# A change to a kernel

A Trainium2 kernel in Tile. Each change is traced through the code before it is run; then its result is given, and at the end why.

## The reference

~~~python
import numpy as np
import jax
import jax.numpy as jnp
def _softmax(x, axis=-1):
    return jax.nn.softmax(x, axis=axis)
def _gelu(x):
    return jax.nn.gelu(x, approximate=True)
def _silu(x):
    return jax.nn.silu(x)
def _sigmoid(x):
    return jax.nn.sigmoid(x)
def _layernorm(x, axis=-1, eps=1e-05):
    m = jnp.mean(x, axis=axis, keepdims=True)
    v = jnp.var(x, axis=axis, keepdims=True)
    return (x - m) / jnp.sqrt(v + eps)
def _scatter_add(tgt, idx, src, axis=0):
    return tgt.at[idx].add(src)
def _segment_sum(src, seg, n):
    return jax.ops.segment_sum(src, seg, n)
kernel_name = 'mk_macaron_d1_jaxref_r8_2745a8'
def setup_inputs(seed: int=0):
    np.random.seed(seed)
    _w = jnp.asarray
    def _L0_attn_setup():
        import jax, jax.numpy as jnp
        import numpy as np
        import math
        HIDDEN = 256
        NUM_HEADS = 16
        HEAD_SIZE = HIDDEN // NUM_HEADS
        BATCH = 2
        SEQ = 256
        key = jax.random.key(seed)
        k_x, k_wq, k_bq, k_wo, k_bo = jax.random.split(key, 5)
        scale_in = 1.0 / math.sqrt(HIDDEN)
        return {'x': jax.random.normal(k_x, (BATCH, SEQ, HIDDEN), dtype=jnp.float32), 'Wqkv': jax.random.normal(k_wq, (HIDDEN, 3 * HIDDEN), dtype=jnp.float32) * scale_in, 'bqkv': jax.random.normal(k_bq, (3 * HIDDEN,), dtype=jnp.float32) * 0.01, 'Wo': jax.random.normal(k_wo, (HIDDEN, HIDDEN), dtype=jnp.float32) * scale_in, 'bo': jax.random.normal(k_bo, (HIDDEN,), dtype=jnp.float32) * 0.01}
    _L0_attn_in = _L0_attn_setup()
    def _L0_ffn_setup():
        import jax, jax.numpy as jnp
        import numpy as np
        HIDDEN = 256
        N_EXPERTS = 8
        N_SHARED = 2
        TOP_K = 2
        MOE_FF = 176
        SHARED_FF = N_SHARED * MOE_FF
        SCALE = 2.5
        BATCH, SEQ = (2, 128)
        key = jax.random.key(seed)
        ks = jax.random.split(key, 8)
        s = 0.02
        return {'hidden_states': jax.random.normal(ks[0], (BATCH, SEQ, HIDDEN), jnp.float32), 'gate_w': jax.random.normal(ks[1], (N_EXPERTS, HIDDEN), jnp.float32) * s, 'shared_wg': jax.random.normal(ks[2], (SHARED_FF, HIDDEN), jnp.float32) * s, 'shared_wu': jax.random.normal(ks[3], (SHARED_FF, HIDDEN), jnp.float32) * s, 'shared_wd': jax.random.normal(ks[4], (HIDDEN, SHARED_FF), jnp.float32) * s, 'exp_wg': jax.random.normal(ks[5], (N_EXPERTS, MOE_FF, HIDDEN), jnp.float32) * s, 'exp_wu': jax.random.normal(ks[6], (N_EXPERTS, MOE_FF, HIDDEN), jnp.float32) * s, 'exp_wd': jax.random.normal(ks[7], (N_EXPERTS, HIDDEN, MOE_FF), jnp.float32) * s}
    _L0_ffn_in = _L0_ffn_setup()
    _d = {'L0_attn_x': _L0_attn_in['x'], 'L0_attn_Wqkv': _L0_attn_in['Wqkv'], 'L0_attn_bqkv': _L0_attn_in['bqkv'], 'L0_attn_Wo': _L0_attn_in['Wo'], 'L0_attn_bo': _L0_attn_in['bo'], 'L0_ffn_gate_w': _L0_ffn_in['gate_w'], 'L0_ffn_shared_wg': _L0_ffn_in['shared_wg'], 'L0_ffn_shared_wu': _L0_ffn_in['shared_wu'], 'L0_ffn_shared_wd': _L0_ffn_in['shared_wd'], 'L0_ffn_exp_wg': _L0_ffn_in['exp_wg'], 'L0_ffn_exp_wu': _L0_ffn_in['exp_wu'], 'L0_ffn_exp_wd': _L0_ffn_in['exp_wd']}
    _x0 = _d['L0_attn_x']
    _d['L0_attn_x'] = jax.random.normal(jax.random.fold_in(jax.random.key(seed), 1), (4, 512, 256), dtype=_x0.dtype)
    del _x0
    return _d
def reference(L0_attn_x, L0_attn_Wqkv, L0_attn_bqkv, L0_attn_Wo, L0_attn_bo, L0_ffn_gate_w, L0_ffn_shared_wg, L0_ffn_shared_wu, L0_ffn_shared_wd, L0_ffn_exp_wg, L0_ffn_exp_wu, L0_ffn_exp_wd):
    def _L0_attn_ref(x, Wqkv, bqkv, Wo, bo):
        import jax, jax.numpy as jnp
        import numpy as np
        import math
        HIDDEN = 256
        NUM_HEADS = 16
        HEAD_SIZE = HIDDEN // NUM_HEADS
        BATCH = 2
        SEQ = 256
        b, s, _ = x.shape
        kqv = x @ Wqkv + bqkv
        kqv = kqv.reshape(b, s, 3, NUM_HEADS, HEAD_SIZE)
        q = kqv[:, :, 0]
        k = kqv[:, :, 1]
        v = kqv[:, :, 2]
        scores = jnp.einsum('bsnh,btnh->bnst', k, q) / math.sqrt(HEAD_SIZE)
        ones = jnp.ones_like(scores)
        scores = jnp.triu(scores) + -10000.0 * jnp.tril(ones, k=-1)
        attn = jax.nn.softmax(scores, axis=2)
        out = jnp.einsum('bnkq,bknh->bqnh', attn, v)
        out = out.reshape(b, s, NUM_HEADS * HEAD_SIZE)
        return out @ Wo + bo
    def _L0_ffn_ref(hidden_states, gate_w, shared_wg, shared_wu, shared_wd, exp_wg, exp_wu, exp_wd):
        import jax, jax.numpy as jnp
        import numpy as np
        HIDDEN = 256
        N_EXPERTS = 8
        N_SHARED = 2
        TOP_K = 2
        MOE_FF = 176
        SHARED_FF = N_SHARED * MOE_FF
        SCALE = 2.5
        BATCH, SEQ = (2, 128)
        B, S, D = hidden_states.shape
        T = B * S
        xf = hidden_states.reshape(T, D)
        scores = jax.nn.sigmoid(xf @ gate_w.T)
        topk_w, topk_idx = jax.lax.top_k(scores, TOP_K)
        topk_w = topk_w / (topk_w.sum(axis=-1, keepdims=True) + 1e-20)
        topk_w = topk_w * SCALE
        shared_out = jax.nn.silu(xf @ shared_wg.T) * (xf @ shared_wu.T) @ shared_wd.T
        h = jax.nn.silu(jnp.einsum('td,efd->etf', xf, exp_wg)) * jnp.einsum('td,efd->etf', xf, exp_wu)
        all_out = jnp.einsum('etf,edf->etd', h, exp_wd)
        picked = all_out[topk_idx, jnp.arange(T)[:, None]]
        routed_out = (topk_w[..., None] * picked).sum(axis=1)
        return (shared_out + routed_out).reshape(B, S, D)
    x = L0_attn_x
    x = x + 0.5 * _L0_ffn_ref(_layernorm(x, axis=-1), L0_ffn_gate_w, L0_ffn_shared_wg, L0_ffn_shared_wu, L0_ffn_shared_wd, L0_ffn_exp_wg, L0_ffn_exp_wu, L0_ffn_exp_wd)
    x = x + _L0_attn_ref(_layernorm(x, axis=-1), L0_attn_Wqkv, L0_attn_bqkv, L0_attn_Wo, L0_attn_bo)
    x = x + 0.5 * _L0_ffn_ref(_layernorm(x, axis=-1), L0_ffn_gate_w, L0_ffn_shared_wg, L0_ffn_shared_wu, L0_ffn_shared_wd, L0_ffn_exp_wg, L0_ffn_exp_wu, L0_ffn_exp_wd)
    return x
_drawn_inputs = setup_inputs
def setup_inputs(seed=0):
    import zlib
    import numpy as np
    out = dict(_drawn_inputs(seed))
    spreads = {}
    factors = {'L0_attn_bqkv': 4.878,
     'L0_attn_bo': 5.872,
     'L0_ffn_gate_w': 8.569,
     'L0_ffn_shared_wg': 2.893,
     'L0_ffn_shared_wu': 2.862,
     'L0_ffn_shared_wd': 2.857,
     'L0_ffn_exp_wg': 2.721,
     'L0_ffn_exp_wu': 2.692,
     'L0_ffn_exp_wd': 2.679}
    for name, (base, spread) in spreads.items():
        noise = np.random.default_rng([zlib.crc32(name.encode()), seed]).standard_normal(out[name].shape)
        drawn = base * np.exp(spread * noise) if base else spread * noise
        out[name] = jnp.asarray(drawn.astype(out[name].dtype))
    for name, factor in factors.items():
        out[name] = (out[name] * factor).astype(out[name].dtype)
    return out
~~~

## The kernel

This version passes the check below. Parts that the changes do not touch are left out, as marked.

~~~python
from contextlib import ExitStack
import concourse.bass as bass
import concourse.tile as tile
from concourse import mybir
from concourse.masks import make_causal_mask, make_identity, make_lower_triangular
from concourse._compat import with_exitstack
F32 = mybir.dt.float32
I32 = mybir.dt.int32
U32 = mybir.dt.uint32
PE = mybir.EngineType.PE
SP = mybir.EngineType.SP
AF = mybir.ActivationFunctionType
ALU = mybir.AluOpType
AX = mybir.AxisListType
PSUM = bass.MemoryType.PSUM
DRAM = bass.MemoryType.DRAM
P = 128
B = 4
S = 512
D = 256
NT = S // P
KD = D // P
H = 16
HD = 16
NG = 4
NH = 2
E = 8
FE = 176
FS = 352
NC = 3
G2 = 2 * FE
FR = FE - P
HP = P // 2
T = B * S
W = D + 16
ROWS = T + P
PADROW = E * ROWS
GROUPS = [range(B), range(B - 1), range(B - 1, B)]
FIRST, MOST, LAST = range(3)
NBS = [len(bs) * S * 2 // P + E - 1 for bs in GROUPS]
NB = max(NBS)
EPS = 1e-5
SCALE = 2.5
MASKED = -10000.0
DROP = -1e30
BIG = 3e38
def rows_of(c):
    return min(P, FS - c * P)
@with_exitstack
def macaron(ctx: ExitStack, tc: tile.TileContext, x_in, wqkv_in, bqkv_in, wo_in, bo_in, gate_in,
            swg_in, swu_in, swd_in, egu_in, ewd_in, out):
    nc = tc.nc
    const = ctx.enter_context(tc.tile_pool(name="const", bufs=1))
    work = ctx.enter_context(tc.tile_pool(name="work", bufs=2))
    dram = ctx.enter_context(tc.tile_pool(name="dram", bufs=1, space=DRAM))
    ps = ctx.enter_context(tc.tile_pool(name="ps", bufs=2, space=PSUM))
    ctx.enter_context(tc.manual_schedule())
    def bank(name, tag, bufs=3):
        return ps.tile([P, S], F32, tag=tag, name=name, bufs=bufs)
    def dense(name):
        return bank(name, "dense", 2)
    xs = [const.tile([P, NT, D], F32, name=f"x{b}") for b in range(B)]
    def load_x(b, eng):
        eng.dma_start(out=xs[b], in_=x_in[b].rearrange("(n p) d -> p n d", p=P))
    gw = const.tile([P, KD, E], F32, name="gw")
    wsg = const.tile([P, KD, FS], F32, name="wsg")
    wsu = const.tile([P, KD, FS], F32, name="wsu")
    wsd = const.tile([P, NC, D], F32, name="wsd")
    wgu = const.tile([P, KD, E * G2], F32, name="wgu")
    wd = const.tile([P, 2, E * D], F32, name="wd")
    wqkv = const.tile([P, KD, 3 * D], F32, name="wqkv")
    wo = const.tile([P, KD, D], F32, name="wo")
    bv = const.tile([P, D], F32, name="bv")
    bo = const.tile([P, D], F32, name="bo")
    bqk = const.tile([P, 2, NH], F32, name="bqk")
# ... lines 76 to 84 left out
    for lo in (0, E * G2 // 2):
# ... lines 86 to 95 left out
    ident = const.tile([P, P], F32, name="ident")
    make_identity(nc, ident)
    power = const.tile([P, NT], F32, name="power")
    nc.vector.memset(power, -0.5)
    desc = const.tile([P, E], F32, name="desc")
    for e in range(E):
        nc.vector.memset(desc[:, e:e + 1], float(E - e))
    triangle = const.tile([P, S], F32, name="triangle")
    nc.gpsimd.memset(triangle, 0.0)
    make_causal_mask(nc, triangle[:, S - P:S], mask_val=DROP)
    later = const.tile([P, P], F32, name="later")
    make_lower_triangular(nc, later, val=1.0, diag=False)
    ones = const.tile([P, P], F32, name="ones")
    nc.gpsimd.memset(ones, 1.0)
    nfloor = const.tile([P, NT], F32, name="nfloor")
# ... lines 111 to 115 left out
    def numbers(pool, name, pattern, base=0, channel=0):
        t = pool.tile([P] + [n for _, n in pattern], F32, name=name)
        nc.gpsimd.iota(t, pattern=pattern, base=base, channel_multiplier=channel,
                       allow_small_or_imprecise_dtypes=True)
        return t
# ... lines 121 to 125 left out
    blank = const.tile([P, W], F32, name="blank")
# ... lines 127 to 130 left out
    ticked = const.tile([1, 1], F32, name="ticked")
    warm = const.tile([P, 1], F32, name="warm")
    nc.scalar.activation(warm, ones[:, 0:1], AF.Exp)
    dispatched, returned = {}, {}
    for g in range(len(GROUPS)):
        dispatched[g] = dram.tile([PADROW + P, W], F32, name=f"dispatched{g}")
        returned[g] = dram.tile([2 * T, D], F32, name=f"returned{g}")
    va = const.tile([P, NT, H, 32], F32, name="va")
    spread = [const.tile([P, NT, 4, 32], F32, name=f"spread{v}") for v in range(2)]
    own = const.tile([P, 2], F32, name="own")
    extra = const.tile([P, 2], F32, name="extra")
    qscale = const.tile([P, 2], F32, name="qscale")
    qbias = const.tile([P, 2, NH], F32, name="qbias")
    kbias = const.tile([P, 2, NH], F32, name="kbias")
    def blanks():
        nc.gpsimd.memset(va, 0.0)
        nc.gpsimd.memset(va[:, :, :, 0:1], 1.0)
        for v in range(2):
            nc.gpsimd.memset(spread[v], 0.0)
    def constants():
        blocks = ident.rearrange("p (r c) -> p r c", c=32)
        for v in range(2):
            nc.vector.tensor_reduce(own[:, v:v + 1], blocks[:, :, 16 * v:16 * v + 16], AX.XY, ALU.add)
            at0 = 16 * (1 - v)
            nc.vector.tensor_reduce(extra[:, v:v + 1], blocks[:, :, at0:at0 + 1], AX.XY, ALU.add)
        nc.vector.tensor_scalar(qscale, extra, -0.25, 0.25, ALU.mult, ALU.add)
        for v in range(2):
            nc.vector.tensor_scalar(qbias[:, v], bqk[:, 0], qscale[:, v:v + 1], None, ALU.mult)
            nc.vector.tensor_scalar(
                kbias[:, v], bqk[:, 1], own[:, v:v + 1], extra[:, v:v + 1], ALU.mult, ALU.add
            )
    stats, roots, shifts, normed = {}, {}, {}, {}
    def measure(b, tiles=range(NT)):
        if tiles[0] == 0:
            stats[b] = work.tile([P, NT, 2], F32, tag="mv", name="mv", bufs=4)
        for t in tiles:
            st = work.tile([P, 6], F32, tag="st", name="st", bufs=4)
            nc.vector.bn_stats(st, xs[b][:, t, :])
            nc.vector.bn_aggr(stats[b][:, t, :], st)
    def root(b):
        rs = work.tile([P, NT], F32, tag="rs", name="rs", bufs=4)
        nc.gpsimd.tensor_scalar(rs, stats[b][:, :, 1], EPS, None, ALU.add)
        nc.gpsimd.tensor_tensor(rs, rs, power, ALU.pow)
        roots[b] = rs
    def offset(b):
        shift = work.tile([P, NT], F32, tag="nmr", name="nmr", bufs=4)
        nc.vector.scalar_tensor_tensor(shift, stats[b][:, :, 0], -1.0, roots[b], ALU.mult, ALU.mult)
        shifts[b] = shift
    def scale(b, tiles=range(NT), pool=None):
        if tiles[0] == 0:
            normed[b] = (pool or work).tile([P, NT, W], F32, tag="xn", name="xn", bufs=4 if pool else 2)
        for t in tiles:
            nc.scalar.activation(
                normed[b][:, t, 0:D], xs[b][:, t, :], AF.Identity,
                bias=shifts[b][:, t:t + 1], scale=roots[b][:, t:t + 1],
            )
    def transposed(src, k, dst):
        pt = dense("pt")
        for t in range(NT):
            nc.tensor.transpose(pt[:, t * P:(t + 1) * P], src[:, t, k * P:(k + 1) * P], ident)
        nc.scalar.copy(dst[:, k, :], pt)
# ... lines 192 to 194 left out
    SYNC = mybir.DependencyInfo(mybir.DependencyClass.Sync, mybir.DependencyReason.DATA)
    def apart(group, members, ins):
        tc.declare_no_dep(ins, group=group, reason="distinct rows")
        tc.add_to_no_dep_group(group, ins)
        members.append(ins)
    def tick():
        nc.gpsimd.memset(ticked, 0.0)
    def after(ins, others):
        for o in others:
            tc.add_manual_dep(ins, o.name, SYNC, reason="rows written through indices")
    def small(tag, shape=(P, NT, E), pool=None):
        if pool:
            return pool.tile(list(shape), F32, tag=f"{tag}w", name=tag)
        return work.tile(list(shape), F32, tag=tag, name=tag)
    def over(v, n):
        return v.unsqueeze(2).to_broadcast([P, n, E])
    def logits(bs, b, half):
        if b == bs[0] and half == 0:
            pl = dense("pl")[:, 0:len(bs) * NT * E]
            tops[bs] = {"pl": pl.rearrange("p (t e) -> p t e", e=E)}
        pl = tops[bs]["pl"]
        for t in (2 * half, 2 * half + 1):
            for k in range(KD):
                nc.tensor.matmul(
                    pl[:, bs.index(b) * NT + t, :],
                    lhsT=rowsT[b][:, k, t * P:(t + 1) * P], rhs=gw[:, k, :],
                    start=(k == 0), stop=(k == KD - 1),
                )
    def sigmoid(bs, i, pool=None):
        r = tops[bs]
        if i == 0:
            r["sc"] = small("r_sc", (P, len(bs) * NT, E), pool)
            nc.vector.tensor_scalar(r["sc"], r["pl"], -80.0, None, ALU.max)
            nc.scalar.activation(r["sc"], r["sc"], AF.Exp, scale=-1.0)
        else:
            nc.vector.tensor_scalar(r["sc"], r["sc"], 1.0, None, ALU.add)
            nc.vector.reciprocal(r["sc"], r["sc"])
    def top(bs, n, pool=None):
        r, nt = tops[bs], len(bs) * NT
        if n == 0:
            r["best"] = small("r_best", (P, 2, nt), pool)
            r["hot"] = small("r_hot", (P, 2, nt, E), pool)
            src = r["sc"]
        else:
            src = small("r_rest", (P, nt, E), pool)
            nc.vector.scalar_tensor_tensor(src, r["hot"][:, 0], -4.0, r["sc"], ALU.mult, ALU.add)
        m = r["best"][:, n]
        nc.vector.tensor_reduce(m, src, AX.X, ALU.max)
        eq = small("r_eq", (P, nt, E), pool)
        nc.vector.tensor_tensor(eq, src, over(m, nt), ALU.is_equal)
        nc.vector.tensor_tensor(eq, eq, desc.unsqueeze(1).to_broadcast([P, nt, E]), ALU.mult)
        km = r[n] = small(f"r_km{n}", (P, nt), pool)
        nc.vector.tensor_reduce(km, eq, AX.X, ALU.max)
        nc.vector.tensor_tensor(r["hot"][:, n], eq, over(km, nt), ALU.is_equal)
        if n == 1:
            r["both"] = small("r_both", (P, nt, E), pool)
            nc.vector.tensor_tensor(r["both"], r["hot"][:, 0], r["hot"][:, 1], ALU.add)
            for i, b in enumerate(bs):
                own = slice(i * NT, (i + 1) * NT)
                tops[b] = {
                    "best": r["best"][:, :, own], "hot": r["hot"][:, :, own],
                    "both": r["both"][:, own], "first": r[0][:, own],
                }
    def count(group, b):
        bs = GROUPS[group]
        if b == bs[0]:
            counts[group] = const.tile([P, len(bs) * NT + 1, E], F32, name=f"counts{group}")
            nc.vector.memset(counts[group][:, 0], 0.0)
        cum = counts[group]
        for t in range(NT):
            n = (b - bs[0]) * NT + t
            nc.vector.tensor_tensor(cum[:, n + 1], cum[:, n], tops[b]["both"][:, t], ALU.add)
    def label(b):
        xn = normed[b]
        nc.gpsimd.memset(xn[:, :, D + 2:W], 0.0)
        nc.gpsimd.tensor_copy(xn[:, :, D], token[:, NT * b:NT * (b + 1)])
        nc.gpsimd.tensor_copy(xn[:, :, D + 1], tops[b]["first"])
    def rank(group, b):
        r = tops[b]
        n = (b - GROUPS[group][0]) * NT
        cum = counts[group][:, n:n + NT]
        pp = dense("pp")[:, 0:NT * E]
        both = r["both"]
        nc.tensor.matmul(pp, lhsT=later, rhs=both.rearrange("p t e -> p (t e)"), start=True, stop=False)
        nc.tensor.matmul(pp, lhsT=ones, rhs=cum.rearrange("p t e -> p (t e)"), start=False, stop=True)
        row = small("r_row")
        nc.vector.tensor_tensor(row, pp.rearrange("p (t e) -> p t e", e=E), first_row, ALU.add)
        sel = small("r_sel", (P, 2, NT, E))
        nc.vector.tensor_tensor(sel, r["hot"], row.unsqueeze(1).to_broadcast([P, 2, NT, E]), ALU.mult)
        dest = small("r_dest", (P, 2, NT))
        nc.vector.tensor_reduce(dest, sel, AX.X, ALU.add)
        at = r["at"] = work.tile([P, 2, NT], U32, tag="r_at", name="r_at")
        nc.vector.tensor_copy(at, dest)
    def gate(group, b):
        best = tops[b]["best"]
        den = small("r_den", (P, NT))
        nc.vector.scalar_tensor_tensor(den, best[:, 0], 1e-20, best[:, 1], ALU.add, ALU.add)
        rec = small("r_rec", (P, NT))
        nc.vector.reciprocal(rec, den)
        g = work.tile([P, 2, NT], F32, tag="gate", name="gate", bufs=B + 1)
        nc.vector.scalar_tensor_tensor(
            g, best, 0.5 * SCALE, rec.unsqueeze(1).to_broadcast([P, 2, NT]), ALU.mult, ALU.mult
        )
        gates[group, b] = g
    def send(group, b, i):
        t, n = i // 2, i % 2
        at = tops[b]["at"]
        tick()
        apart(f"moved{group}", moves[group], nc.gpsimd.indirect_dma_start(
            out=dispatched[group][:], out_offset=bass.IndirectOffsetOnAxis(ap=at[:, n, t:t + 1], axis=0),
            in_=normed[b][:, t, :], in_offset=None,
        ).ins)
    def value(ap, engine, top):
        return nc.values_load(
            ap, engines=[engine], min_val=0, max_val=top,
            skip_runtime_bounds_check_because="the table is made from counts that add up to the tokens",
        )
    tables = {}
    def plan(group, pool=None):
        nb, tiles = NBS[group], len(GROUPS[group]) * NT
        spare, used = None if pool else work.tile([P, S], F32, tag="h", name="spare", bufs=NC + 1), [0]
        def small(name, shape, dt=F32, keep=False):
            if pool or keep:
                return (pool or work).tile(list(shape), dt, tag=f"p_{name}{group}", name=f"p_{name}", bufs=1)
            n = shape[1] * (shape[2] if len(shape) > 2 else 1)
            lo, used[0] = used[0], used[0] + n
            t = spare[:, lo:lo + n]
            return t.rearrange("p (a b) -> p a b", b=shape[2]) if len(shape) > 2 else t
        total = dense("total")[:, 0:E]
        nc.tensor.matmul(total, lhsT=ones, rhs=counts[group][:, tiles], start=True, stop=True)
        apart(f"moved{group}", moves[group], nc.sync.dma_start(
            out=dispatched[group][PADROW:PADROW + P, :], in_=blank
        ).ins)
        pads = small("pads", (P, E), I32, True)
        nc.vector.tensor_tensor(pads, total, first_row[:, 0], ALU.add)
        for e in range(E):
            r = value(pads[0:1, e:e + 1], SP, PADROW - P)
            apart(f"moved{group}", moves[group], nc.sync.dma_start(
                out=dispatched[group][bass.ds(r, P), :], in_=blank
            ).ins)
        more = small("more", (P, E, tiles))
        nc.vector.tensor_tensor(
            more, total.unsqueeze(2).to_broadcast([P, E, tiles]),
            filled[:, 0:tiles].unsqueeze(1).to_broadcast([P, E, tiles]), ALU.is_gt,
        )
        need = small("need", (P, E))
        nc.vector.tensor_reduce(need, more, AX.X, ALU.add)
        end = small("end", (P, E))
        nc.vector.tensor_tensor_scan(end, ones[:, 0:E], need, 0.0, ALU.mult, ALU.add)
        ends = end.unsqueeze(1).to_broadcast([P, nb, E])
        past = small("past", (P, nb, E))
        nc.vector.tensor_tensor(past, block[:, 0:nb].unsqueeze(2).to_broadcast([P, nb, E]), ends, ALU.is_ge)
        ex = small("ex", (P, nb))
        nc.vector.tensor_reduce(ex, past, AX.X, ALU.add)
        nc.vector.tensor_tensor(past, past, ends, ALU.mult)
        st = small("st", (P, nb))
        nc.vector.tensor_reduce(st, past, AX.X, ALU.max)
        row = small("row", (P, nb))
        nc.vector.scalar_tensor_tensor(row, st, -float(P), block_row[:, 0:nb], ALU.mult, ALU.add)
        nc.vector.scalar_tensor_tensor(row, ex, float(ROWS), row, ALU.mult, ALU.add)
        rows_i = small("rows", (P, nb), I32, True)
        nc.vector.tensor_scalar(rows_i, row, float(PADROW), None, ALU.min)
        gu_i = small("gu", (P, nb), I32, True)
        nc.vector.tensor_scalar(gu_i, ex, E - 1.0, float(G2), ALU.min, ALU.mult)
        d_i = small("d", (P, nb), I32, True)
        nc.vector.tensor_scalar(d_i, ex, E - 1.0, float(D), ALU.min, ALU.mult)
        number = small("number", (P, nb), keep=True)
        nc.vector.tensor_scalar(number, ex, -1.0, float(E), ALU.mult, ALU.add)
        tables[group] = rows_i, gu_i, d_i, number
    def experts(fp, groups, beside):
        pairs = [(g, list(range(j, min(j + 2, NBS[g])))) for g in groups for j in range(0, NBS[g], 2)]
        AHEAD = 3
        xbs, wrs, ids, xTs, hTs = {}, {}, {}, {}, {}
        hbs = [fp.tile([P, 3, P], F32, name=f"hb{i}") for i in range(2)]
        for hb in hbs:
            nc.vector.memset(hb[:, 1], 0.0)
        def load(p):
            g, js = pairs[p]
            xb = fp.tile([P, 2, W], F32, tag="xb", name="xb", bufs=5)
            for i, j in enumerate(js):
                r = value(tables[g][0][0:1, j:j + 1], SP, PADROW)
                ins = nc.sync.dma_start(out=xb[:, i], in_=dispatched[g][bass.ds(r, P), :]).ins
                after(ins, moves[g])
            xbs[p] = xb
            if len(js) > 1:
                wr = wrs[p] = fp.tile([P, D], F32, tag="wr", name="wr", bufs=AHEAD + 4)
                o = value(tables[g][2][0:1, js[1]:js[1] + 1], SP, (E - 1) * D)
                nc.sync.dma_start(out=wr[HP:HP + FR], in_=ewd_in[P:FE, bass.ds(o, D)])
        def turn_rows(p):
# ... lines 384 to 389 left out
            xT = fp.tile([P, 2, KD, P], F32, tag="xT", name="xT", bufs=2)
            nc.scalar.copy(xT[:, 0:n], pt[:, 0:n])
            xTs[p] = xT
            second = fp.tile([P, 2], F32, tag="second", name="second", bufs=3)
# ... lines 394 to 396 left out
            to = fp.tile([P, 2], U32, tag="to", name="to", bufs=6)
# ... lines 398 to 401 left out
        def gate_up(p):
            g, js = pairs[p]
            xT, n = xTs.pop(p), len(js)
            a = fp.tile([P, 2, FE], F32, tag="ab", name="ab", bufs=2)
# ... lines 406 to 424 left out
        def turn_hidden(p):
            hb, n = hbs[p % 2], len(pairs[p][1])
            pt = dense("ht").rearrange("p (c q) -> p c q", q=P)
            for c in range(n + 1):
                nc.tensor.transpose(pt[:, c], hb[:, c], ident)
            hT = fp.tile([P, 3, P], F32, tag="hT", name="hT", bufs=2)
            nc.vector.tensor_copy(hT[:, 0:n + 1], pt[:, 0:n + 1])
            hTs[p] = hT
        def down(p):
            g, js = pairs[p]
            hT, n, to = hTs.pop(p), len(js), ids.pop(p)
            pys = [bank("yb", "b")[:, 0:D] for _ in js]
            os = [value(tables[g][2][0:1, j:j + 1], PE, (E - 1) * D) for j in js]
            for i, o in enumerate(os):
                nc.tensor.matmul(pys[i], lhsT=hT[:, 2 * i], rhs=wd[:, 0, bass.ds(o, D)], start=True, stop=False)
            rests = [wd[0:FR, 1, bass.ds(os[0], D)]]
            if n > 1:
                rests.append(wrs.pop(p)[HP:HP + FR])
            for i, rest in enumerate(rests):
                r = slice(i * HP, i * HP + FR)
                nc.tensor.matmul(pys[i], lhsT=hT[r, 1], rhs=rest, start=False, stop=True)
            y = fp.tile([P, 2, D], F32, tag="yb", name="yb", bufs=3)
            for i in range(n):
                (nc.vector.tensor_copy if i else nc.scalar.copy)(y[:, i], pys[i])
                tick()
                apart(f"back{g}", backs[g], nc.gpsimd.indirect_dma_start(
                    out=returned[g][:], out_offset=bass.IndirectOffsetOnAxis(ap=to[:, i:i + 1], axis=0),
                    in_=y[:, i], in_offset=None, bounds_check=2 * T - 1, oob_is_err=False,
                ).ins)
        N = len(pairs)
# ... lines 455 to 462 left out
            for f, *args in beside.get(s, ()):
                f(*args)
    fetched = {}
    def fetch(group, b, pool=None, both=False):
        ys = fetched[group, b] = (pool or work).tile(
            [P, 2, NT, D], F32, tag="ys", name="ys", bufs=B if pool else 1
        )
        for q in range(NT // 2):
            for n in range(2):
                lo = n * T + b * S + 2 * q * P
                ins = (nc.scalar if both and n else nc.sync).dma_start(
                    out=ys[:, n, 2 * q:2 * q + 2],
                    in_=returned[group][lo:lo + 2 * P, :].rearrange("(t p) d -> p t d", p=P),
                ).ins
                after(ins, backs[group])
    def merge(group, b, t):
        for n in range(2):
            nc.vector.scalar_tensor_tensor(
                xs[b][:, t], fetched[group, b][:, n, t], gates[group, b][:, n, t:t + 1], xs[b][:, t],
                ALU.mult, ALU.add,
            )
    def weighted(group, b, i):
        t, n = i // 2, i % 2
        y = fetched[group, b][:, n, t]
        nc.scalar.mul(y, y, gates[group, b][:, n, t:t + 1])
    def joined(group, b, i):
        t, n = i // 2, i % 2
        nc.gpsimd.tensor_tensor(xs[b][:, t], xs[b][:, t], fetched[group, b][:, n, t], ALU.add)
    def store(b, q):
        nc.sync.dma_start(
            out=out[b, 2 * q * P:(2 * q + 2) * P, :].rearrange("(n p) d -> p n d", p=P),
            in_=xs[b][:, 2 * q:2 * q + 2],
        )
    hs, pending, waiting = {}, [], []
    UNITS = NC + 2
    def shared(b, i, silu, ring):
        xnT = rowsT[b]
        if i < NC:
            c, m = i, rows_of(i)
            gs = []
            for w in (wsg, wsu):
                gs.append(bank("gs", "a"))
                for k in range(KD):
                    nc.tensor.matmul(
                        gs[-1][:m], lhsT=w[:, k, c * P:c * P + m], rhs=xnT[:, k, :],
                        start=(k == 0), stop=(k == KD - 1),
                    )
            def gated():
                h = hs[b, c] = work.tile([P, S], F32, tag="h", name="h", bufs=NC + 1)
                if silu:
                    nc.scalar.activation(h[:m], gs[0][:m], AF.Silu)
                else:
                    nc.scalar.activation(h[:m], gs[0][:m], AF.Tanh, scale=0.5)
                    nc.vector.scalar_tensor_tensor(h[:m], h[:m], 1.0, gs[0][:m], ALU.add, ALU.mult)
                nc.vector.scalar_tensor_tensor(
                    h[:m], h[:m], 1.0 if silu else 0.5, gs[1][:m], ALU.mult, ALU.mult
                )
            return gated
        q = i - NC
        po = (bank("po", "a") if ring else dense("po")).rearrange("p (i d) -> p i d", d=D)
        for i in range(2):
            t = 2 * q + i
            for c in range(NC):
                m = rows_of(c)
                nc.tensor.matmul(
                    po[:, i, :], lhsT=hs[b, c][:m, t * P:(t + 1) * P], rhs=wsd[:m, c, :],
                    start=(c == 0), stop=(c == NC - 1),
                )
        def added():
            xv = xs[b][:, 2 * q:2 * q + 2, :]
            nc.vector.scalar_tensor_tensor(xv, po, 0.5, xv, ALU.mult, ALU.add)
        return added
    def flush():
        while pending:
            pending.pop(0)()
    def fill(silu=True, lag=1, ring=False):
        flush()
        pending.append(shared(*waiting.pop(0), silu, ring))
        if not lag:
            flush()
    def wait_with(*bs):
        todo = [[(b, i) for i in range(UNITS)] for b in bs]
        waiting.extend(todo[0][:NC])
        for n, units in enumerate(todo):
            if n + 1 < len(todo):
                waiting.append(todo[n + 1][0])
            waiting.extend(units[NC:])
            if n + 1 < len(todo):
                waiting.extend(todo[n + 1][1:NC])
    LEAD = 10
    PER = 2 * NT
    TILES = [0, 3, 2, 1]
    def attention(ap, beside):
# ... lines 556 to 558 left out
        def turn_in(b, k):
            if k == 0:
                xnTs[b] = work.tile([P, KD, S], F32, tag="xnT", name="xnT")
            transposed(normed[b], k, xnTs[b])
        def project(b, half, s, k):
            if k == 0:
                pqs[b] = dense("pq")
            pq, c0 = pqs[b], s * D + half * P
            nc.tensor.matmul(
                pq, lhsT=wqkv[:, k, c0:c0 + P], rhs=xnTs[b][:, k, :], start=(k == 0), stop=(k == KD - 1)
            )
            if k < KD - 1:
                return
            name = ("qT", "kT")[s]
            to = ap.tile([P, 2, S], F32, tag=name, name=name, bufs=3)
            for v in range(2):
                if s == 0:
                    bias, scale = qbias[:, v, half:half + 1], qscale[:, v:v + 1]
                else:
                    bias, scale = kbias[:, v, half:half + 1], own[:, v:v + 1]
                nc.scalar.activation(to[:, v], pq, AF.Identity, bias=bias, scale=scale)
            (qs, ks)[s][b, half] = to
        def values(b, i, n):
# ... lines 582 to 595 left out
        def behind(b):
            bh = ap.tile([P, 2, H, 1 + HD], F32, tag="behind", name="behind")
            live = va[:, :, :, 0:1 + HD]
            nc.gpsimd.tensor_tensor(bh[:, 1], live[:, 2], live[:, 3], ALU.add)
            nc.gpsimd.tensor_tensor(bh[:, 0], live[:, 1], bh[:, 1], ALU.add)
            sums[b] = [bh[:, 0], bh[:, 1], live[:, 3]]
        def bias(b, q):
            xv = xs[b][:, 2 * q:2 * q + 2]
            nc.gpsimd.tensor_tensor(xv, xv, bo.unsqueeze(1).to_broadcast([P, 2, D]), ALU.add)
        def rows(r):
            return slice(32 * r, 32 * r + 32)
        def max_pair(w, pair):
            b, g, t = w // 16, w // 4 % 4, TILES[w % 4]
            half, v, n = g // 2, g % 2, (t + 1) * P
            if w % 16 == 0 and pair == 0:
                mxs[b] = ap.tile([P, NT, H], F32, tag="mx", name="mx", bufs=2)
# ... lines 612 to 625 left out
        def spread_out(j):
            b, g = j // 4, j % 4
            nc.vector.scalar_tensor_tensor(
                spread[g % 2][:, :, :, 16 * (1 - g % 2)], mxs[b][:, :, 4 * g:4 * g + 4], -1.0,
                nfloor.unsqueeze(2).to_broadcast([P, NT, 4]), ALU.mult, ALU.min,
            )
        def shift(j):
            b, g = j // 4, j % 4
            q, sp = qs[b, g // 2], spread[g % 2]
            pm = dense("pm")
            for t in range(NT):
                nc.tensor.transpose(pm[:, t * P:(t + 1) * P], sp[:, t].rearrange("p r c -> p (r c)"), ident)
            nc.vector.tensor_tensor(q[:, g % 2], q[:, g % 2], pm, ALU.add)
        def exp_pair(w, pair):
            b, g, c = w // 16, w // 4 % 4, w % 4
            half, v, n = g // 2, g % 2, S - c * P
            if w not in prs:
                prs[w] = ap.tile([P, 4, n], F32, tag=f"pr{c}", name=f"pr{c}", bufs=2 if c < 1 else 1)
# ... lines 644 to 656 left out
        def weigh(j, c):
            b, g = j // 4, j % 4
            if c == 0:
                avs[j] = dense("av")
            av = avs[j]
            pr = prs.pop(4 * j + c)
            for r in range(4):
                nc.tensor.matmul(
                    av[rows(r), c * P:S], lhsT=va[:, c, 4 * g + r, :], rhs=pr[:, r],
                    start=(c == 0), stop=(c == NT - 1),
                )
            if c == NT - 1:
                if g == 0:
                    oTs[b] = ap.tile([P, NG, S], F32, tag="oT", name="oT")
                nc.scalar.copy(oTs[b][:, g, :], av)
        def masked_weight(b):
            we = ap.tile([P, NT, H], F32, tag="we", name="we", bufs=1)
            nc.vector.scalar_tensor_tensor(
                we, mxs[b], -1.0, nfloor.unsqueeze(2).to_broadcast([P, NT, H]), ALU.mult, ALU.min
            )
            nc.vector.tensor_scalar(we, we, -MASKED, MASKED, ALU.min, ALU.add)
            nc.scalar.activation(we, we, AF.Exp)
            wes[b] = we
            os[b] = ap.tile([P, NT, H, 1 + HD], F32, tag="o", name="o")
        def masked(b, t):
            pw = dense("pw")[:, 0:H * (1 + HD)].rearrange("p (h d) -> p h d", d=1 + HD)
            nc.tensor.matmul(pw, lhsT=later, rhs=va[:, t, :, 0:1 + HD], start=True, stop=(t == NT - 1))
            if t < NT - 1:
                nc.tensor.matmul(pw, lhsT=ones, rhs=sums[b][t], start=False, stop=True)
            nc.vector.tensor_tensor(
                os[b][:, t], pw, wes[b][:, t].unsqueeze(2).to_broadcast([P, H, 1 + HD]), ALU.mult
            )
        def normalize(b, t):
            if t == 0:
                ats[b] = ap.tile([P, NT, D], F32, tag="at", name="at")
            pa = dense("pa")
            for g in range(NG):
                nc.tensor.transpose(pa[:, g * P:(g + 1) * P], oTs[b][:, g, t * P:(t + 1) * P], ident)
            o = os[b][:, t]
            nc.vector.tensor_tensor(o, o, pa.rearrange("p (h d) -> p h d", d=32)[:, :, 0:1 + HD], ALU.add)
            rc = ap.tile([P, H], F32, tag="rc", name="rc", bufs=2)
            nc.vector.reciprocal(rc, o[:, :, 0])
            nc.gpsimd.tensor_tensor(
                ats[b][:, t].rearrange("p (h d) -> p h d", d=HD), o[:, :, 1:1 + HD],
                rc.unsqueeze(2).to_broadcast([P, H, HD]), ALU.mult,
            )
        def turn(b, k):
            if k == 0:
                aTs[b] = work.tile([P, KD, S], F32, tag="fT", name="aT")
            transposed(ats[b], k, aTs[b])
        def output(b, i, n):
            if n == 0:
                pys[b] = dense("py").rearrange("p (j d) -> p j d", d=D)
            py, t = pys[b], 2 * i + n
            for k in range(KD):
                nc.tensor.matmul(
                    py[:, n], lhsT=aTs[b][:, k, t * P:(t + 1) * P], rhs=wo[:, k, :],
                    start=(k == 0), stop=(k == KD - 1),
                )
            if n == 1:
                xv = xs[b][:, 2 * i:2 * i + 2]
                nc.vector.tensor_tensor(xv, xv, py, ALU.add)
        def at_round(s, f, *args):
            beside.setdefault(s, []).append((f, args))
        NW = 16 * B
        for j in range(4 * B - 1):
# ... lines 723 to 758 left out
        def run(first, end):
            for s in range(first, end):
                u = s + LEAD
                if 0 <= u < 2 * NW:
                    max_pair(u // 2, u % 2)
                if 0 <= s < 2 * NW:
                    exp_pair(s // 2, 1 - s % 2)
                for f, args in beside.get(s, []):
                    f(*args)
        fetch(FIRST, 0)
        for _ in range(5):
            fill()
        for t in (0, 1):
            merge(FIRST, 0, t)
        for i in range(NT, 2 * NT):
            weighted(FIRST, 0, i)
            joined(FIRST, 0, i)
        measure(0)
        root(0)
        fill()
        offset(0)
        scale(0)
        fill(ring=True)
        for k in range(KD):
            turn_in(0, k)
        fill(ring=True)
        for half in range(2):
            for s in range(2):
                if (half, s) != (1, 1):
                    for k in range(KD):
                        project(0, half, s, k)
        flush()
        for k in range(KD):
            at_round(-LEAD, project, 0, 1, 1, k)
        for i in range(2):
            for n in range(2):
                at_round(-8 + 2 * i + n, values, 0, i, n)
        run(-LEAD, 2 * NW)
        b, j = B - 1, 4 * B - 1
        top((b - 1,), 1)
        count(MOST, b - 1)
        label(b - 1)
        for c in range(NT):
            weigh(j, c)
        fill()
        rank(MOST, b - 1)
        for i in range(2 * NT):
            send(MOST, b - 1, i)
        gate(MOST, b - 1)
        fill()
        normalize(b, 0)
        normalize(b, 1)
        normalize(b, 2)
        normalize(b, 3)
        fill()
        for k in range(KD):
            turn(b, k)
        plan(MOST)
        fill()
        for n in range(2):
            output(b, 0, n)
        measure(b, (0, 1))
        fill()
        for n in range(2):
            output(b, 1, n)
        measure(b, (2, 3))
        root(b)
    def turn_out(b, k, pool=None, tag="fT"):
        if k == 0:
            rowsT[b] = (pool or work).tile([P, KD, S], F32, tag=tag, name="fT", bufs=2)
        transposed(normed[b], k, rowsT[b])
    def start(fp):
        def turned(b):
            for k in range(KD):
                turn_out(b, k, fp if b < 2 else None)
        def scored(bs):
            for b in bs:
                for half in range(2):
                    logits(bs, b, half)
        def choose(bs, pool=None):
            sigmoid(bs, 1, pool)
            for n in range(2):
                top(bs, n, pool)
            for b in bs:
                count(FIRST, b)
        def scatter(b):
            rank(FIRST, b)
            label(b)
            for i in range(2 * NT):
                send(FIRST, b, i)
            gate(FIRST, b)
        def units(n):
            for _ in range(n):
                fill()
        wait_with(*range(B))
        measure(0)
# ... lines 855 to 857 left out
        scale(0, pool=fp)
# ... lines 859 to 862 left out
        scale(1, pool=fp)
# ... lines 864 to 896 left out
    kept = dram.tile([P, KD, S], F32, name="kept")
    def keep(b):
        nc.sync.dma_start(out=kept, in_=rowsT[b])
    def fetch_kept(b):
        rowsT[b] = work.tile([P, KD, S], F32, tag="xnT", name="kT")
        nc.sync.dma_start(out=rowsT[b], in_=kept)
    with tc.tile_pool(name="experts0", bufs=1) as fp:
# ... lines 904 to 906 left out
    def at_round(s, f, *args):
        beside.setdefault(s, []).append((f, args))
    for b in range(1, B):
        r0 = 8 * NT * b
        at_round(r0 - 44 if b > 1 else -LEAD, fetch, FIRST, b)
        for i in range(2 * NT):
            at_round(r0 - 39 + i, weighted, FIRST, b, i)
            at_round(r0 - 38 + i, joined, FIRST, b, i)
        for t in range(NT):
            at_round(r0 - 36 + 2 * t, measure, b, (t,))
        at_round(r0 - 29, root, b)
        at_round(r0 - 27, offset, b)
        for i in range(2):
            at_round(r0 - 26 + i, scale, b, (2 * i, 2 * i + 1))
    for b in range(B - 2):
        r0 = 8 * NT * b
        for t in range(NT):
            at_round(r0 + 55 + t, measure, b, (t,))
        at_round(r0 + 59, root, b)
        at_round(r0 + 61, offset, b)
        for i in range(2):
            at_round(r0 + 62 + i, scale, b, (2 * i, 2 * i + 1))
            at_round(r0 + 68 + i, turn_out, b, i)
            at_round(r0 + 71, logits, (b,), b, i)
        at_round(r0 + 72, sigmoid, (b,), 0)
        at_round(r0 + 73, sigmoid, (b,), 1)
        at_round(r0 + 74, top, (b,), 0)
        at_round(r0 + 75, top, (b,), 1)
        at_round(r0 + 76, count, MOST, b)
        at_round(r0 + 76, label, b)
        at_round(r0 + 77, rank, MOST, b)
        for i in range(2 * NT):
            at_round(r0 + 78 + i, send, MOST, b, i)
        at_round(r0 + 86, gate, MOST, b)
    b, r0 = B - 2, 8 * NT * (B - 2)
    for t in range(NT):
        at_round(r0 + 47 + t, measure, b, (t,))
    at_round(r0 + 51, root, b)
    at_round(r0 + 53, offset, b)
    for i in range(2):
        at_round(r0 + 54 + i, scale, b, (2 * i, 2 * i + 1))
        at_round(r0 + 56, turn_out, b, i)
        at_round(r0 + 59, logits, (b,), b, i)
    at_round(r0 + 60, sigmoid, (b,), 0)
    at_round(r0 + 61, sigmoid, (b,), 1)
    at_round(r0 + 62, top, (b,), 0)
    at_round(70, wait_with, 0)
    for s in (73, 78, 81, 86, 93):
        at_round(s, fill, False, 0)
    at_round(102, keep, 1)
    at_round(113, fetch_kept, 1)
    at_round(117, wait_with, 1)
    for s in (118, 121, 124, 127):
        at_round(s, fill, False)
    at_round(127, wait_with, 2)
    at_round(127, wait_with, 3)
    with tc.tile_pool(name="attention", bufs=1) as ap:
        attention(ap, beside)
    with tc.tile_pool(name="experts2", bufs=1) as fp:
        b = B - 1
        steps = {}
        def at_step(s, f, *args):
            steps.setdefault(s, []).append((f, *args))
        at_step(0, offset, b)
        at_step(0, scale, b)
        at_step(0, fill)
        at_step(1, flush)
        for k in range(KD):
            at_step(2, turn_out, b, k, None, "xnT")
        for half in range(2):
            at_step(3, logits, (b,), b, half)
        at_step(4, sigmoid, (b,), 0)
        at_step(5, sigmoid, (b,), 1)
        for n in range(2):
            at_step(5 + n, top, (b,), n)
        at_step(6, count, LAST, b)
        at_step(6, label, b)
        at_step(7, rank, LAST, b)
        for i in range(2 * NT):
            at_step(8 + i // 2, send, LAST, b, i)
        at_step(8, gate, LAST, b)
        at_step(9, plan, LAST, fp)
        n = (NBS[MOST] + 1) // 2 + (NBS[LAST] + 1) // 2
        for s in (10, 11, 12, n, n + 1):
            at_step(s, fill)
        at_step(13, flush)
        at_step(n + 2, flush)
        n = (NBS[MOST] + 1) // 2 + 2
        for c in range(B - 1):
            at_step(n + c, fetch, MOST, c, fp)
            for t in range(NT):
                at_step(n + 2 + 2 * c + t // 2, merge, MOST, c, t)
                if t % 2:
                    at_step(n + 2 + 2 * c + t // 2, store, c, t // 2)
        experts(fp, [MOST, LAST], steps)
        fetch(LAST, b, fp, True)
        for q in range(NT // 2):
            merge(LAST, b, 2 * q)
            for i in (4 * q + 2, 4 * q + 3):
                weighted(LAST, b, i)
                joined(LAST, b, i)
            store(b, q)
def kernel(**inputs):
    import numpy as np
    import concourse.bacc as bacc
    from concourse.bass_utils import run_bass_kernel_spmd
    a = {k.split("_", 1)[1]: np.asarray(v) for k, v in inputs.items()}
    heads = np.arange(D).reshape(NH, 4, 2, HD).transpose(0, 2, 1, 3).reshape(D)
    cols = np.concatenate([np.arange(2 * D), 2 * D + heads])
    given = {
        "x": a["attn_x"],
        "wqkv": a["attn_Wqkv"][:, cols],
        "bqkv": a["attn_bqkv"][cols],
        "wo": a["attn_Wo"][heads],
        "bo": a["attn_bo"],
        "gate": a["ffn_gate_w"].T,
        "swg": a["ffn_shared_wg"].T,
        "swu": a["ffn_shared_wu"].T,
        "swd": a["ffn_shared_wd"].T,
        "egu": np.concatenate([a["ffn_exp_wg"], a["ffn_exp_wu"]], axis=1).reshape(E * G2, D).T,
        "ewd": a["ffn_exp_wd"].transpose(2, 0, 1).reshape(FE, E * D),
    }
    nc = bacc.Bacc("TRN2", target_bir_lowering=False, num_devices=1)
    arrays, args = {}, []
    for name, v in given.items():
        v = np.ascontiguousarray(v)
        arrays[f"in_{name}"] = v
        args.append(nc.dram_tensor(f"in_{name}", v.shape, mybir.dt.from_np(v.dtype), kind="ExternalInput").ap())
    args.append(nc.dram_tensor("out", (B, S, D), F32, kind="ExternalOutput").ap())
    with tile.TileContext(nc) as tc:
        macaron(tc, *args)
    r = run_bass_kernel_spmd(nc, [arrays], core_ids=[0])
    return r.results[0]["out"]
~~~

## The check

Each version is built for the chip and then run in the instruction-level simulator with its race detector on. The run must end, and the outputs must be finite and agree with the reference within bounds. A version can fail by a data race, a semaphore race, a deadlock, NaN or inf, wrong values, a read of memory that it has not written, or a refusal by the build. The simulator fills memory that was never written with NaN and refuses most reads of bytes that still belong to an earlier tile. Tile gives a tile its slot at its first write; tiles of one tag take their slots in the order in which the code first writes them, while other ready work may be reordered; a deadlock over slots is found when the kernel is built.

## Change 1, to the kernel above

~~~diff
--- before.py
+++ after.py
@@ -463,16 +463,16 @@
             for f, *args in beside.get(s, ()):
                 f(*args)
     fetched = {}
-    def fetch(group, b, pool=None, both=False):
+    def fetch(group, b, pool=None, both=False, parts=((0, 1), (2, 3))):
         ys = fetched[group, b] = (pool or work).tile(
             [P, 2, NT, D], F32, tag="ys", name="ys", bufs=B if pool else 1
         )
-        for q in range(NT // 2):
+        for ts in parts:
             for n in range(2):
-                lo = n * T + b * S + 2 * q * P
+                lo, size = n * T + b * S + ts[0] * P, len(ts) * P
                 ins = (nc.scalar if both and n else nc.sync).dma_start(
-                    out=ys[:, n, 2 * q:2 * q + 2],
-                    in_=returned[group][lo:lo + 2 * P, :].rearrange("(t p) d -> p t d", p=P),
+                    out=ys[:, n, ts[0]:ts[-1] + 1],
+                    in_=returned[group][lo:lo + size, :].rearrange("(t p) d -> p t d", p=P),
                 ).ins
                 after(ins, backs[group])
     def merge(group, b, t):
@@ -500,7 +500,8 @@
         if i < NC:
             c, m = i, rows_of(i)
             gs = []
-            for w in (wsg, wsu):
+            def products(n):
+                w = (wsg, wsu)[n]
                 gs.append(bank("gs", "a"))
                 for k in range(KD):
                     nc.tensor.matmul(
@@ -517,10 +518,10 @@
                 nc.vector.scalar_tensor_tensor(
                     h[:m], h[:m], 1.0 if silu else 0.5, gs[1][:m], ALU.mult, ALU.mult
                 )
-            return gated
+            return products, gated
         q = i - NC
         po = (bank("po", "a") if ring else dense("po")).rearrange("p (i d) -> p i d", d=D)
-        for i in range(2):
+        def products(i):
             t = 2 * q + i
             for c in range(NC):
                 m = rows_of(c)
@@ -531,15 +532,28 @@
         def added():
             xv = xs[b][:, 2 * q:2 * q + 2, :]
             nc.vector.scalar_tensor_tensor(xv, po, 0.5, xv, ALU.mult, ALU.add)
-        return added
+        return products, added
     def flush():
         while pending:
             pending.pop(0)()
     def fill(silu=True, lag=1, ring=False):
         flush()
-        pending.append(shared(*waiting.pop(0), silu, ring))
+        products, post = shared(*waiting.pop(0), silu, ring)
+        for n in range(2):
+            products(n)
+        pending.append(post)
         if not lag:
             flush()
+    opened = []
+    def half(silu=True):
+        if not opened:
+            flush()
+            opened.append(shared(*waiting.pop(0), silu, False))
+            opened[0][0](0)
+        else:
+            products, post = opened.pop()
+            products(1)
+            post()
     def wait_with(*bs):
         todo = [[(b, i) for i in range(UNITS)] for b in bs]
         waiting.extend(todo[0][:NC])
@@ -696,7 +710,7 @@
             nc.vector.tensor_tensor(o, o, pa.rearrange("p (h d) -> p h d", d=32)[:, :, 0:1 + HD], ALU.add)
             rc = ap.tile([P, H], F32, tag="rc", name="rc", bufs=2)
             nc.vector.reciprocal(rc, o[:, :, 0])
-            nc.gpsimd.tensor_tensor(
+            (nc.gpsimd if b < B - 1 else nc.vector).tensor_tensor(
                 ats[b][:, t].rearrange("p (h d) -> p h d", d=HD), o[:, :, 1:1 + HD],
                 rc.unsqueeze(2).to_broadcast([P, H, HD]), ALU.mult,
             )
@@ -795,25 +809,18 @@
                 at_round(-8 + 2 * i + n, values, 0, i, n)
         run(-LEAD, 2 * NW)
         b, j = B - 1, 4 * B - 1
-        top((b - 1,), 1)
-        count(MOST, b - 1)
-        label(b - 1)
         for c in range(NT):
             weigh(j, c)
-        fill()
-        rank(MOST, b - 1)
-        for i in range(2 * NT):
+        for i in range(2, 2 * NT):
             send(MOST, b - 1, i)
         gate(MOST, b - 1)
         fill()
-        normalize(b, 0)
-        normalize(b, 1)
-        normalize(b, 2)
-        normalize(b, 3)
+        fill()
+        for t in range(NT):
+            normalize(b, t)
         fill()
         for k in range(KD):
             turn(b, k)
-        plan(MOST)
         fill()
         for n in range(2):
             output(b, 0, n)
@@ -942,22 +949,27 @@
     for t in range(NT):
         at_round(r0 + 47 + t, measure, b, (t,))
     at_round(r0 + 51, root, b)
-    at_round(r0 + 53, offset, b)
+    at_round(r0 + 52, offset, b)
     for i in range(2):
-        at_round(r0 + 54 + i, scale, b, (2 * i, 2 * i + 1))
-        at_round(r0 + 56, turn_out, b, i)
-        at_round(r0 + 59, logits, (b,), b, i)
-    at_round(r0 + 60, sigmoid, (b,), 0)
-    at_round(r0 + 61, sigmoid, (b,), 1)
-    at_round(r0 + 62, top, (b,), 0)
+        at_round(r0 + 53 + i, scale, b, (2 * i, 2 * i + 1))
+        at_round(r0 + 55, turn_out, b, i)
+        at_round(r0 + 57, logits, (b,), b, i)
+        at_round(r0 + 58 + i, sigmoid, (b,), i)
+        at_round(r0 + 62 + i, send, MOST, b, i)
+    for n in range(2):
+        at_round(r0 + 59 + n, top, (b,), n)
+    at_round(r0 + 60, count, MOST, b)
+    at_round(r0 + 60, label, b)
+    at_round(r0 + 61, rank, MOST, b)
+    at_round(r0 + 61, plan, MOST)
     at_round(70, wait_with, 0)
     for s in (73, 78, 81, 86, 93):
         at_round(s, fill, False, 0)
     at_round(102, keep, 1)
     at_round(113, fetch_kept, 1)
     at_round(117, wait_with, 1)
-    for s in (118, 121, 124, 127):
-        at_round(s, fill, False)
+    for s in (118, 119, 120, 121, 122, 123, 125, 127):
+        at_round(s, half, False)
     at_round(127, wait_with, 2)
     at_round(127, wait_with, 3)
     with tc.tile_pool(name="attention", bufs=1) as ap:
@@ -987,10 +999,11 @@
         at_step(8, gate, LAST, b)
         at_step(9, plan, LAST, fp)
         n = (NBS[MOST] + 1) // 2 + (NBS[LAST] + 1) // 2
-        for s in (10, 11, 12, n, n + 1):
-            at_step(s, fill)
+        for at in (10, 11, 12):
+            at_step(at, fill)
         at_step(13, flush)
-        at_step(n + 2, flush)
+        for f in (fill, fill, flush):
+            at_step(n + 2, f)
         n = (NBS[MOST] + 1) // 2 + 2
         for c in range(B - 1):
             at_step(n + c, fetch, MOST, c, fp)
@@ -999,13 +1012,15 @@
                 if t % 2:
                     at_step(n + 2 + 2 * c + t // 2, store, c, t // 2)
         experts(fp, [MOST, LAST], steps)
-        fetch(LAST, b, fp, True)
-        for q in range(NT // 2):
-            merge(LAST, b, 2 * q)
-            for i in (4 * q + 2, 4 * q + 3):
-                weighted(LAST, b, i)
-                joined(LAST, b, i)
-            store(b, q)
+        fetch(LAST, b, fp, True, ((0,), (3,), (1,), (2,)))
+        for i in (2 * NT - 2, 2 * NT - 1):
+            weighted(LAST, b, i)
+            joined(LAST, b, i)
+        merge(LAST, b, 0)
+        merge(LAST, b, 1)
+        store(b, 0)
+        merge(LAST, b, 2)
+        store(b, 1)
 def kernel(**inputs):
     import numpy as np
     import concourse.bacc as bacc
~~~

### Trace

1. The hunks in order.
 - `fetch` gains `parts`: the rows of `returned` and slices of `ys` (tag "ys") are chosen by `ts`.
 - `shared` returns `products, post`: PSUM tag "a" for `gs`, "dense" or "a" for `po`.
 - `fill` calls `products(0)`, `products(1)` and queues `post`. The new `half` splits one unit over two calls through `opened`.
 - `normalize` multiplies on the Vector engine for the last batch.
 - The attention tail loses `top`, `count`, `label`, `rank`, two sends and `plan(MOST)`; one fill moves.
 - Batch 2's routing moves to earlier rounds, ending with `plan(MOST)` at `r0 + 61`. Eight `half` rounds replace four fills.
 - In the last phase two fills go to step `n + 2`; the final fetch is per tile, with a new merge order.

2. `fetch`. The default gives `ts=(0,1)`: `lo = n*T + b*S`, size 256, `ys[:, n, 0:2]`; then `(2,3)`: offset 256, `ys[:, n, 2:4]`. These are the old values. The last call has one tile each: for `(3,)`, `lo` adds 384, size 128, `ys[:, n, 3:4]`, and "(t p) d" gives t = 1. The tiles 0, 3, 1, 2 cover `ys`, and each DMA still gets `after(ins, backs[group])`. Tag "ys" in the pool has 4 slots, for three MOST fetches and this one.

3. The final merges. `weighted`/`joined` with i = 6, 7 give t = 3, n = 0, 1. `merge` covers t = 0, 1, then `store(b, 0)`; `merge` 2, then `store(b, 1)`, which reads tiles 2 and 3. Every tile gets both contributions once, before its store. All of it goes through SBUF tiles that Tile tracks.

4. Do the closures in `shared` hold the right variables? In the first branch `products(n)` reads `c`, `m`, `gs`, `xnT` from `shared`, and `gs[0]`, `gs[1]` come in the order wsg, wsu. In the second, `i`, `c`, `m`, `t` are local to `products`, so `q` and `po` stay as set. `added` uses `q`, `po`. Old and new `fill` issue the same instructions.

5. The name `half`. The main body later runs `for half in range(2)` in "experts2", which rebinds the function in that scope. The `at_round(s, half, False)` calls come earlier and store the function object. The loops called `half` in `attention` and `scored` are local to those functions. No later call uses the name.

6. The unit counts. `wait_with(1)` at 117 queues (1,0)..(1,4). Calls at 118/119, 120/121, 122/123 and 125/127 run (1,0), (1,1), (1,2), (1,3). At 127 `half` is registered before the `wait_with` calls, and (1,4) is left first. The tail has five fills: (1,4), (2,0), (2,1), (2,2), (2,3), as many as before. Step 0 takes (2,4); steps 10, 11, 12 take (3,0)..(3,2); step `n + 2` takes (3,3), (3,4) and flushes. n = 16 + 8 = 24, and the old code already needed its flush at step 26, so the hidden loop must reach that step. `added` for batch 3 is thus done before the last merges.

7. Held "a" banks. `gs[0]` is open from 118 to 119 while its second half and its readers come later. Would `max_pair` exhaust the ring of 3? Its guard is `u < 2 * NW` with u = s + 10; at s = 118, u = 128, and the guard is false. From 118 on no `max_pair` runs. The old fills held two such banks for three rounds in the same stretch, so one held bank asks for less.

8. Routing order for batch 2 (r0 = 64). `root` 115, `offset` 116, `scale` 117 and 118, `turn_out` 119, `logits` 121, `sigmoid` 122 and 123, `top` 0 at 123, `top` 1 at 124. Within 123 `sigmoid` 1 is registered before `top` 0; within 124 `top` precedes `count` and `label`; at 125 `rank` precedes `plan`. The sends i = 0, 1 fall at 126 and 127, and the tail sends 2..7. Every name is set first: `tops[b]` by `top` 1, "at" by `rank`. `label` writes columns D..W of `normed[2]` before the first send reads them.

9. `plan(MOST)` before the sends. It needs `counts[1][:, 12]`; counts of batches 0, 1, 2 come at 76, 108, 124, so the last entry is written. The blank rows start at `total + first_row`, past every ranked token, and PADROW lies beyond all experts. The sends write rows below the totals. So the undeclared order inside `moved1` touches distinct rows, and `load` still waits for all of `moves[1]`.

10. Space of `spare`: 96 + 8 + 8 + 248 + 31*3 = 453 of 512 columns. Tag "h" has 4 slots: (1,0), (1,1), (1,2) are written by 123, `spare` takes the fourth at 125. (2,0) can take the slot that `spare` frees at the end of `plan(MOST)`; (2,1) and (2,2) take slots that batch 1's tiles free after unit (1,4), which precedes them in the tail. No cycle of waits arises there.

11. The "dense" ring of 2. `pl` lives from 121 to `sigmoid` 0 at 122; `po` of (1,3) from 125 to 127. In both gaps the items of `attention` for rounds 121, 125 and 126 run, because its entries are appended after the main body's. `pp` and `total` precede `po` in 125 and each is read at once. Trouble would need an `av` still open together with another "dense" tile inside those gaps; a third live tile would wait on a later instruction. The schedule of `weigh` and `masked` lies in the left-out lines 723 to 758 and is not guessed at. The printed lines show at most two simultaneous tiles if only `av` or short-lived tiles meet these.

12. PSUM contents of the split `po`. `products(0)` fills columns 0..255 to completion; `products(1)` starts a group with the start flag in the same bank. The Trainium skill's PSUM page says the flag clears written-bits over the bank, not data, and the first group has no further accumulation. `added` reads both halves in round 127, right after `products(1)`.

13. The Vector multiply in `normalize` takes `o` and a broadcast `rc`, both SBUF tiles from partition 0, and writes `ats[b]` in SBUF. That is a legal pair, and the tracked dependencies of `turn` are the same.

14. `rowsT[2]` under tag "fT" moves by one round; its readers (2,0)..(2,2) run in the tail, while `aT` of batch 3 takes the other slot. `rowsT[1]` is the kept copy fetched at 113, read from 118.

15. Weighing: data flow, row ranges, slots of "h" and unit counts close. The riskiest new access is the long-lived `po` in a two-slot ring, closed in the printed lines by the `half` at 127 running before that round's attention items, with a remaining chance of a slot deadlock from unseen rounds. The forecast is a pass.

Verdict before the run: it passes the check (chance of passing: 74 in 100).

### Result

The version passed the check. It also gave the right result on a Trainium2 chip.

## Why change 1 passed

A near version gave wrong values:

~~~text
output 0 (4, 512, 256): relative error 1.826e-01 (under 2e-2 is asked for); farthest at (2, 49, 105): -1.1625169515609741 for 1.2940579652786255
~~~

From that version to this one:

~~~diff
--- before.py
+++ after.py
@@ -956,6 +956,7 @@
         at_round(r0 + 57, logits, (b,), b, i)
         at_round(r0 + 58 + i, sigmoid, (b,), i)
-        at_round(r0 + 59 + i, top, (b,), i)
         at_round(r0 + 62 + i, send, MOST, b, i)
+    for n in range(2):
+        at_round(r0 + 59 + n, top, (b,), n)
     at_round(r0 + 60, count, MOST, b)
     at_round(r0 + 60, label, b)
~~~

In round `r0 + 59` = 123, two entries act on the same tile `r["sc"]`. `sigmoid` with i = 0 (round 122) leaves exp of the negated logit there; only `sigmoid` with i = 1 adds 1.0 and takes the reciprocal. `top` 0 must read the finished scores.

`at_round` appends to a list, and `run` calls a round's entries in list order. The passing code registers `sigmoid, (b,), i` for both i, and `top` only afterwards in `for n in range(2):`. Round 123 therefore runs `sigmoid` 1, then `top` 0, and `top` 1 follows at 124.

The near version put `at_round(r0 + 59 + i, top, (b,), i)` in the same loop. At i = 0 that queued `top` 0 for round 123 before i = 1 queued `sigmoid` 1 there. `top` 0 then took its maximum over exp(-logit), so it chose the lowest-scoring expert and stored an unfinished value in `best`; `top` 1 ran on finished scores. Wrong experts and gates follow for batch 2, with no race and no NaN. The message fits: relative error 1.826e-01, farthest at index (2, 49, 105), in batch 2. Dependency tracking could not help, since it preserves the written order. The rule comes from the code.

The trace in hindsight. The forecast was right. Step 8 decided it: "Within 123 `sigmoid` 1 is registered before `top` 0" is the fact the near version breaks. The recount agrees: `top` at 123 and 124, `count` and `label` at 124, `rank` and `plan` at 125, 453 of 512 columns, n = 24, five tail fills.

Step 15 ranked the long-lived `po` as riskiest, although the near fault lay in the order of step 8; step 8 did not spell out what a swap would cost. Step 11 rested on the left-out schedule of `weigh` and `masked`; the pass settles its open doubt about a slot deadlock, and the chip run gave the right result.

To carry over. When stages of one chain are moved into a shared round through an appended list, write out that round's entries in registration order and check that the last writer of each shared tile comes before its reader, above all when one loop registers several stages at different offsets.
